# A change to a kernel

A Trainium2 kernel in raw Bass. Each change is traced through the code before it is run; then its result is given, and at the end why.

## The inputs

From the reference program:

~~~python
kernel_name = 'mk_decoder_postln_d1_seqx_r8_4bc967'
~~~

The reference program's inputs, by name, type and shape:

~~~text
x: float32 [32, 64, 512]
ctx_4096: float32 [32, 64, 512]
L0_xattn_Wq: float32 [512, 64]
L0_xattn_Wk: float32 [512, 64]
L0_xattn_Wv: float32 [512, 64]
L0_xattn_Wo: float32 [64, 512]
L0_xattn_bo: float32 [64]
L0_xattn_g: float32 [1, 64, 1]
L0_ffn_w_gate: float32 [1376, 512]
L0_ffn_w_up: float32 [1376, 512]
L0_ffn_w_down: float32 [512, 1376]
~~~

## The kernel

This version passes the check below. Parts that the changes do not touch are left out, as marked.

~~~python
import itertools
import math
from contextlib import ExitStack
import concourse.bass as bass
from concourse import mybir
from concourse.bass import ds
ALU = mybir.AluOpType
ACT = mybir.ActivationFunctionType
F32 = mybir.dt.float32
BF16 = mybir.dt.bfloat16
FP8 = mybir.dt.float8e4
I32 = mybir.dt.int32
X = mybir.AxisListType.X
P = 128
class Chain:
# ... lines 16 to 18 left out
    def link(self, ins, alone=False):
        self.count = self.count + 1
        ins.then_inc(self.sem, 1)
        if alone:
            self.wait_alone(self.eng, self.sem, self.before_loop + self.count)
        else:
            self.eng.wait_ge(self.sem, self.before_loop + self.count)
# ... lines 26 to 34 left out
def decoder_kernel(nc, x, ctx_in, Wq, Wk, Wv, Wo, bo, g, w_gate, w_up, w_down, out):
    B, C, L = x.shape
    HID, DIM = Wq.shape
    DH = DIM
    HEADS = HID // DH
    FFN = w_gate.shape[0]
    GRP = 32
    T = B * C // P
    NJ = HID // P
    NT = L // P
    KT = L // P
# ... lines 46 to 50 left out
    SCALE = float(DH) ** -0.5
    TINY = 2.0 ** math.floor(math.log2(1e-30))
    LG = L // 4
    CL = 8
    CHUNKS = LG // CL
    with ExitStack() as stack:
        def sb(name, shape, dt=F32):
            return stack.enter_context(nc.sbuf_tensor(name, shape, dt))
        def sem(name):
            return stack.enter_context(nc.semaphore(name))
        bank = [stack.enter_context(nc.psum_tensor(f"bank{i}", [P, 512], F32)) for i in range(8)]
        xt = sb("xt", [P, T, L])
        ident = sb("ident", [P, P])
        ident_bf = sb("ident_bf", [P, P], BF16)
        wg_area = sb("wg_area", [P, KT * FFN // 2])
        wgT = wg_area[:].bitcast(BF16).rearrange("p (k f) -> p k f", k=KT)
        wuT = sb("wuT", [P, KT, FFN], BF16)
# ... lines 68 to 74 stand in the diff
        st6 = sb("st6", [P, 6])
        mv = sb("mv", [P, 2])
        carrier = sb("carrier", [1, 16], I32)
        eps_tile = sb("eps_tile", [P, 1])
        vare = sb("vare", [P, 1])
        rstd = sb("rstd", [P, 1])
        AREA = 29264
        big = sb("big", [P, AREA])
        off = 0
        def cut(n):
            nonlocal off
            off += n
            assert off <= AREA
            return big[:, off - n:off]
# ... lines 89 to 104 left out
        wqn = wg_area[:, 0:NJ * 3 * C].rearrange("p (t c) -> p t c", t=NJ)
        wkn = wg_area[:, NJ * 3 * C:NJ * 6 * C].rearrange("p (t c) -> p t c", t=NJ)
        wvn = wg_area[:, NJ * 6 * C:NJ * 7 * C].rearrange("p (t c) -> p t c", t=NJ)
        won = wg_area[0:C, NJ * 7 * C:NJ * 7 * C + HID]
        woT = wg_area[:, NJ * 7 * C + HID:NJ * 8 * C + HID].rearrange("p (t c) -> p t c", t=NJ)
        off = 0
        EK = cut(2 * NJ * L).rearrange("p (b j n) -> p b j n", b=2, j=NJ)
        EQ = cut(2 * NT * HID).rearrange("p (b i h) -> p b i h", b=2, i=NT)
        ET = cut(NT * HID).rearrange("p (i h) -> p i h", i=NT)
        PTs = cut(NJ * L).rearrange("p (j n) -> p j n", j=NJ)
# ... lines 115 to 121 stand in the diff
        qmax = cut(2 * NT * HEADS).rearrange("p (b i h) -> p b i h", b=2, i=NT)
# ... lines 123 to 129 stand in the diff
        off = 0
        hs = cut(FFN)
        hh = cut(FFN)
        hy = cut(FFN)
        h8 = cut(FFN // 4).bitcast(FP8)
        hq = cut(FFN // 2).bitcast(BF16)
        hqT = cut(FT * P // 2).bitcast(BF16).rearrange("p (f t) -> p f t", f=FT)
        xy = cut(L)
        x8 = cut(L // 4).bitcast(FP8)
# ... lines 139 to 172 left out
        s.x1_ready = sem("x1_ready")
        s.x1s_ready = sem("x1s_ready")
        s.ctx_loaded = sem("ctx_loaded")
        s.klog_ready = sem("klog_ready")
        s.qlog_ready = sem("qlog_ready")
        s.k_max_ready = sem("k_max_ready")
        s.k_exp_done = sem("k_exp_done")
        s.q_shifted = sem("q_shifted")
        s.q_exp_done = sem("q_exp_done")
        s.q_rec_ready = sem("q_rec_ready")
        s.p_ready = sem("p_ready")
        s.ctxT_ready = sem("ctxT_ready")
        s.ctxT_copied = sem("ctxT_copied")
        s.kT_ready = sem("kT_ready")
        s.kT_copied = sem("kT_copied")
        s.at_ready = sem("at_ready")
        s.at_copied = sem("at_copied")
        s.gt_ready = sem("gt_ready")
        s.gt_copied = sem("gt_copied")
        s.pqT_ready = sem("pqT_ready")
        s.pqT_copied = sem("pqT_copied")
        s.y_ready = sem("y_ready")
        s.y_biased = sem("y_biased")
        s.y_squared = sem("y_squared")
        s.y_ss = sem("y_ss")
        s.y_normed = sem("y_normed")
        s.yT_ready = sem("yT_ready")
        s.x2_added = sem("x2_added")
        s.x2_ready = sem("x2_ready")
# ... lines 202 to 219 left out
        ctx_tok = ctx_in.rearrange("(t b) c l -> t (b c) l", b=2)
        out_tok = out.rearrange("(t b) c l -> t (b c) l", b=2)
        DN = L // P
        GU = 2 * FT
        ITEMS = DN + GU
        EARLY = 6
        carriers = itertools.cycle(range(16))
        def wait_alone(dve, semaphore, value):
            dve.wait_ge(semaphore, value)
# ... lines 229 to 234 stand in the diff
            return a.unsqueeze(2).to_broadcast([a.shape[0], n, GRP])
        block = stack.enter_context(nc.Block())
        @block.sync
        def _(sp):
            sp.dma_start(wqn[:, :, C:2 * C], Wq.rearrange("(t p) c -> p t c", p=P)).then_inc(s.small_loaded, 16)
            sp.dma_start(wkn[:, :, C:2 * C], Wk.rearrange("(t p) c -> p t c", p=P)).then_inc(s.small_loaded, 16)
            sp.dma_start(wvn, Wv.rearrange("(t p) c -> p t c", p=P)).then_inc(s.small_loaded, 16)
            sp.dma_start(won, Wo).then_inc(s.small_loaded, 16)
            sp.dma_start(bo_all[:], bo.rearrange("(a c) -> a c", a=1).to_broadcast([P, C])).then_inc(s.small_loaded, 16)
            for h in range(2):
                sp.dma_start(g8[C * h:C * h + C, :], g.rearrange("a c b -> (a c) b")).then_inc(s.small_loaded, 16)
            def load_w(slot, src):
                rows, cols = src.shape
                sp.dma_start(wst[0:rows, slot, 0:cols], src).then_inc(s.w_loaded[slot], 16)
# ... lines 249 to 255 left out
            sp.dma_start(xt[:], x_tok).then_inc(s.xt_loaded, 16)
# ... lines 257 to 259 left out
            with sp.Fori(0, FT - 1) as i:
                for w, src in enumerate((w_gate, w_up)):
                    sp.wait_ge(s.w_quantized, 2 * i + w + DN - 1)
                    load_w(w, src[ds(i * P, P), :])
            for w, src in enumerate((w_gate, w_up)):
                sp.wait_ge(s.w_quantized, ITEMS - 3 + w)
                load_w(w, src[(FT - 1) * P:FFN, :])
            sp.dma_start(ctxs, ctx_tok[0]).then_inc(s.ctx_loaded, 16)
            with sp.Fori(1, T) as t:
                sp.wait_ge(s.klog_ready, 8 * t)
                sp.wait_ge(s.ctxT_ready, t)
                sp.dma_start(ctxs, ctx_tok[t]).then_inc(s.ctx_loaded, 16)
# ... lines 272 to 276 left out
        def _(pool):
            ch = Chain(pool, s.pool_chain, wait_alone)
            ch.link(pool.memset(ident[:], 0.0))
            ch.link(pool.affine_select(out=ident[:], in_=ident[:], compare_op=ALU.not_equal, fill=1.0, base=0,
                                       pattern=[[-1, P]], channel_multiplier=1))
            pool.tensor_copy(ident_bf[:], ident[:]).then_inc(s.consts, 1)
# ... lines 283 to 291 left out
            def shift_w(q, slot, rows, cols):
                pool.wait_ge(s.w_scaled, q + 1)
                src = groups(wst[0:rows, slot, 0:cols])
                pool.tensor_tensor(src, src, spread(q_inv[0:rows, slot, 0:cols // GRP], cols // GRP),
# ... lines 296 to 307 left out
            for c in range(2):
                copy_q(c, c, True)
            with pool.Fori(1, CHUNKS // 2) as i:
                for k in range(2):
                    shift_w(2 * i + k + DN + EARLY - 2, k, P, L)
                    copy_q(2 * i + k, k)
            for w in range(2):
                shift_w(ITEMS - 2 + w, w, FR, L)
            def ln_rsqrt(n):
# ... lines 317 to 326 stand in the diff
                    e = EQ[:, par, i].rearrange("p (h d) -> p h d", d=DH)
                    r = qsum[:, par, HEADS * i:HEADS * (i + 1)].unsqueeze(2).to_broadcast([P, HEADS, DH])
                    pool.tensor_tensor(e, e, r, ALU.mult).then_inc(s.p_ready, 1)
            def norm_y(b, par):
                y = Ysb[:, :, C * par:C * par + C]
                pool.wait_ge(s.y_biased, b + 1)
                pool.tensor_tensor(Ysq, y, y, ALU.mult).then_inc(s.y_squared, 1)
# ... lines 334 to 356 stand in the diff
                pool.wait_ge(s.h_inv_ready, t + 1)
                pool.tensor_tensor(groups(hy), groups(hh), spread(hk[1], GH), ALU.mult).then_inc(s.hy_ready, 1)
            scale_h(0)
            with pool.Fori(1, T) as t:
                ch.enter(t - 1, 1)
                scale_h(t)
                ln_rsqrt(2 * T - 1 + t)
            ch.leave(T - 1)
            ln_rsqrt(3 * T - 1)
        @block.vector
        def _(dve):
            ch = Chain(dve, s.dve_chain, wait_alone)
            def group_scales(src, amax, inv, scale):
                ch.link(dve.tensor_reduce(amax, groups(src), X, ALU.max, apply_absolute_value=True))
                ch.link(dve.tensor_scalar(amax.bitcast(I32), amax.bitcast(I32), 0x7F800000, None, ALU.bitwise_and))
                ch.link(dve.tensor_scalar(scale, amax, TINY, 2.0 ** -7, ALU.max, ALU.mult))
                return dve.tensor_scalar(inv.bitcast(I32), scale.bitcast(I32), -1.0, float(254 << 23),
                                         ALU.mult, ALU.add)
            def to_fp8(o8, y):
                return dve.tensor_scalar(o8, y, 240.0, -240.0, ALU.min, ALU.max, saturate=False)
            def scale_w(q, slot, rows, cols, loaded):
                gr = cols // GRP
                dve.wait_ge(s.w_loaded[slot], loaded)
                group_scales(wst[0:rows, slot, 0:cols],
                             *(a[0:rows, slot, 0:gr] for a in (q_amax, q_inv, q_scale))).then_inc(s.w_scaled, 1)
            def quantize_w(q, slot, rows, cols, first=False):
                gr = cols // GRP
                wait_alone(dve, s.w_shifted, q + 1)
                ch.link(to_fp8(w8[0:rows, slot, 0:cols], wst[0:rows, slot, 0:cols]), alone=True)
                if not first:
                    wait_alone(dve, s.w_transposed, q - 1)
                dve.tensor_tensor(groups(wbf[0:rows, slot, 0:cols]), groups(w8[0:rows, slot, 0:cols]),
                                  spread(q_scale[0:rows, slot, 0:gr], gr), ALU.mult).then_inc(s.w_quantized, 1)
# ... lines 390 to 403 left out
            def shift_scores(c, k):
                dve.wait_ge(s.scores_ready, c + 1)
                scores = bank[k][:, 0:CL * B].rearrange("p (l m) -> p l m", m=B)
                ch.link(dve.tensor_reduce(s_max[:, k], scores, X, ALU.max))
                dve.tensor_tensor(sc[:, k], scores, s_max[:, k].unsqueeze(2).to_broadcast([P, CL, B]),
                                  ALU.subtract).then_inc(s.scores_shifted, 1)
            def probs(c, k, first=False):
                dve.wait_ge(s.exp_ready, c + 1)
                ch.link(dve.tensor_reduce(s_sum[:, k], sc[:, k], X, ALU.add))
                ch.link(dve.reciprocal(s_sum[:, k], s_sum[:, k]))
                ch.link(dve.tensor_tensor(sc[:, k], sc[:, k], s_sum[:, k].unsqueeze(2).to_broadcast([P, CL, B]),
# ... lines 415 to 419 left out
            def add_msg(c, k):
                for a in range(2):
                    dve.wait_ge(s.msg_ready, 2 * c + a + 1)
                    m = bank[4 + 2 * k + a][:].rearrange("p (l h tj) -> p h tj l", l=CL // 2, h=2)
                    for h in range(2):
                        rows = slice(C * h, C * h + C)
                        r = xt[rows].rearrange("p t (j l) -> p (t j) l", j=4)[:, :, ds(c * CL + a * (CL // 2), CL // 2)]
                        last = dve.scalar_tensor_tensor(out=r, in0=r, scalar=2.0, in1=m[rows, h],
                                                        op0=ALU.mult, op1=ALU.add)
# ... lines 429 to 433 left out
            def turn(i):
                for k in range(2):
                    c = 2 * i + k
                    h = c + EARLY - 2
                    shift_scores(c, k)
                    quantize_w(DN + h, k, P, L)
                    add_msg(c - 2, k)
                    probs(c, k)
                    last = isinstance(i, int) and k == 1
                    scale_w(DN + h + 1, 1 - k, FR if last else P, L, 16 * (DN // 2 + EARLY // 2) + 16 * i + 16 * k)
            with dve.Fori(1, CHUNKS // 2 - 1) as i:
                ch.enter(i - 1, 16)
                turn(i)
            ch.leave(CHUNKS // 2 - 2)
            turn(CHUNKS // 2 - 1)
            scale_w(ITEMS - 1, 1, FR, L, gu_loaded(GU - 1))
            add_msg(CHUNKS - 2, 0)
            quantize_w(ITEMS - 2, 0, FR, L)
# ... lines 452 to 526 stand in the diff
                ch.link(dve.tensor_tensor(groups(xy), groups(xt[:, t, :]), spread(xk[1], GX), ALU.mult), alone=True)
                ch.link(to_fp8(x8, xy), alone=True)
                if not isinstance(t, int):
                    wait_alone(dve, s.xqT_ready, t)
                dve.tensor_tensor(groups(xqb), groups(x8), spread(xk[2], GX), ALU.mult).then_inc(s.xq_ready, 1)
            def hidden(t):
                for c, (c0, w) in enumerate(CH):
                    dve.wait_ge(s.silu_ready, NC * t + c + 1)
                    if c == 0 and not isinstance(t, int):
# ... lines 536 to 540 left out
            def quantize_h(t):
                wait_alone(dve, s.hy_ready, t + 1)
                ch.link(to_fp8(h8, hy), alone=True)
                if not isinstance(t, int):
# ... lines 545 to 547 left out
            def result(t):
                dve.wait_ge(s.down_ready, t + 1)
                ch.link(dve.tensor_tensor(yo, xt[:, t, :], bank[7][:], ALU.add), alone=True)
                layernorm(2 * T + t, xo, yo, stored=16 * t).then_inc(s.out_ready, 1)
            quantize_x(0)
            hidden(0)
            with dve.Fori(1, T) as t:
                ch.enter(t - 1, 12)
# ... lines 556 to 559 left out
            ch.leave(T - 1)
# ... lines 561 to 563 left out
        def _(act):
            def copy(dst, src):
                return act.activation(dst, src, ACT.Copy)
            for w, dst in enumerate((WqT, WkT)):
                for par in range(2):
                    act.wait_ge(s.proj_transposed, 2 * w + par + 1)
                    copy(dst[:, par], bank[4 + 2 * w + par][:]).then_inc(s.proj_copied, 1)
            act.wait_ge(s.wo_transposed, 1)
# ... lines 572 to 578 stand in the diff
                src = bank[2 + w][:].bitcast(BF16)[:, 0:KT * P].rearrange("p (k r) -> p k r", k=KT)
                copy((wgT, wuT)[w][:, :, r0], src[:, :, 0:rows]).then_inc(s.w_copied, 1)
            def copy_down(q, w):
                act.wait_ge(s.w_transposed, q + 1)
                lo = bank[2 * w][:].bitcast(BF16).rearrange("p (f o) -> p f o", o=P)
                hi = bank[2 * w + 1][:].bitcast(BF16).rearrange("p (f o) -> p f o", o=P)
                o0 = slice(P * q, P * q + P)
                copy(wdT[:, 0:8, o0], lo)
                copy(wdT[:, 8:FT - 1, o0], hi[:, 0:FT - 9])
                copy(wdT[0:FR, FT - 1, o0], hi[0:FR, FT - 9]).then_inc(s.w_copied, 1)
            for q in range(DN):
                copy_down(q, q % 2)
            for h in range(EARLY):
                copy_gu(DN + h, h % 2, P, slice(h // 2 * P, h // 2 * P + P))
            act.wait_ge(s.consts, 9)
            act.wait_ge(s.x_loaded, 16 * 6)
            def copy_x(c, k):
                for h in range(2):
                    rows = slice(C * h, C * h + C)
                    src = x64[rows].rearrange("c n (j l) -> c n j l", j=2)[:, :, :, ds(c * CL, CL)]
                    last = copy(xs[rows, k, :, 2 * h:2 * h + 2].rearrange("c l j n -> c n j l"), src)
                last.then_inc(s.xs_ready, 1)
            def turn(i, copies=True):
                for k in range(2):
                    c = 2 * i + k
                    act.wait_ge(s.scores_shifted, c + 1)
                    act.activation(sc[:, k], sc[:, k], ACT.Exp, scale=float(C) ** -0.5).then_inc(s.exp_ready, 1)
                    if copies:
                        act.wait_ge(s.scores_ready, c + 1)
                        copy_x(c + 2, k)
                    late = not (isinstance(i, int) and i == 0)
                    if late:
                        copy_gu(c + DN + EARLY - 2, k, P, ds((i + EARLY // 2 - 1) * P, P))
                    act.wait_ge(s.pT_ready, c + 1)
                    if late:
                        act.wait_ge(s.msg_ready, 2 * c - 2)
                    for j in range(4):
                        rows = slice(B * j, B * j + B)
                        last = copy(pd[rows, k, :, :, :, j], pT[rows, k].rearrange("p l (t h) -> p l h t", h=2))
                    last.then_inc(s.pd_ready, 1)
            copy_x(0, 0)
            copy_x(1, 1)
            turn(0)
            with act.Fori(1, CHUNKS // 2 - 1) as i:
                turn(i)
# ... lines 624 to 673 stand in the diff
                for c, (c0, w) in enumerate(CH):
                    act.wait_ge(s.gu_ready, NC * t + c + 1)
                    if not isinstance(t, int):
                        act.wait_ge(s.h_ready, NC * t + c + 1 - NC)
                    act.activation(hs[:, c0:c0 + w], bank[1 + c][:, 0:w], ACT.Silu).then_inc(s.silu_ready, 1)
            def copy_h(t):
                act.wait_ge(s.hT_ready, 2 * t + 1)
                src = bank[0][:].bitcast(BF16).rearrange("p (f n) -> p f n", n=P)
                copy(hqT[:, 0:6], src[:, 0:6]).then_inc(s.hT_copied, 1)
                act.wait_ge(s.hT_ready, 2 * t + 2)
                copy(hqT[:, 6:FT - 1], src[:, 0:FT - 7])
                copy(hqT[0:FR, FT - 1], src[0:FR, FT - 7]).then_inc(s.hT_copied, 1)
# ... lines 686 to 691 left out
        def _(pe):
            pe.wait_ge(s.consts, 9)
            pe.wait_ge(s.small_loaded, 16 * 7)
            for w, src in enumerate((wqn, wkn)):
                for par in range(2):
                    for j in range(NJ):
                        last = pe.transpose(bank[4 + 2 * w + par][:, P * j:P * j + P],
                                            src[:, j, C - C * par:3 * C - C * par], ident[:])
                    last.then_inc(s.proj_transposed, 1)
            pe.wait_ge(s.proj_copied, 4)
            for j in range(NJ):
                last = pe.transpose(bank[4][:, C * j:C * j + C], won[:, P * j:P * j + P], ident[0:C, 0:C])
            last.then_inc(s.wo_transposed, 1)
            pe.wait_ge(s.wo_copied, 1)
# ... lines 706 to 712 stand in the diff
                pe.wait_ge(s.w_copied, q - 1)
                o = bank[2 + w][:].bitcast(BF16)
                for k in range(KT):
                    last = pe.transpose(o[:, P * k:P * k + rows], wbf[0:rows, w, P * k:P * k + P],
                                        ident_bf[0:rows, 0:rows])
                last.then_inc(s.w_transposed, 1)
            def transpose_down(q, w):
                pe.wait_ge(s.w_quantized, q + 1)
# ... lines 721 to 753 left out
            def turn(i, ahead=True):
                early = isinstance(i, int) and i == 0
                for k in range(2):
                    c = 2 * i + k
                    if ahead:
                        scores(c + 2, k)
                    if not early:
                        transpose_gu(c + DN + EARLY - 2, k, P)
                    messages(c, k, early)
            pe.wait_ge(s.b_copied, 2)
            for c in range(2):
                scores(c, c, True)
            turn(0)
            with pe.Fori(1, CHUNKS // 2 - 1) as i:
                turn(i)
            turn(CHUNKS // 2 - 1, False)
            for w in range(2):
# ... lines 771 to 833 stand in the diff
                    for j in range(NJ):
# ... lines 835 to 859 stand in the diff
                    pe.wait_ge(s.x2_ready, T)
                o = bank[0][:].bitcast(BF16)
                for k in range(KT):
                    last = pe.transpose(o[:, P * k:P * k + P], xqb[:, P * k:P * k + P], ident_bf[:])
                last.then_inc(s.xqT_ready, 1)
                pe.wait_ge(s.xqT_copied, t + 1)
                for c, (c0, w) in enumerate(CH):
                    if not isinstance(t, int):
# ... lines 868 to 872 left out
            def down(t, next_t):
# ... lines 874 to 884 left out
                if not (isinstance(t, int) and t == 0):
# ... lines 886 to 911 left out
~~~

## The check

Each version is built for the chip and then run in the instruction-level simulator with its race detector on. The run must end, and the outputs must be finite and agree with the reference within bounds. A version can fail by a data race, a semaphore race, a deadlock, NaN or inf, wrong values, a read of memory that it has not written, or a refusal by the build. The simulator fills memory that was never written with NaN and refuses most reads of bytes that still belong to an earlier tile. The race detector takes semaphore waits and drains, with what follows from them, as order. Queue order serves between TensorE's matmuls and transposes, except in the row-tile case below; on another engine it does not order a compute instruction's write after an earlier compute instruction's read, whatever the distance. It also counts as data races, when nothing orders them, two engines on one PSUM bank and 32-partition quadrant, reads included; two matmuls from different row tiles of one tiling mode into one bank and quadrant; and two Pool instructions in which different Q7 cores both read or both write the same 16 partitions, the cores being counted from each operand's start partition. A wait on an engine's compute instruction covers its earlier compute instructions. Most reads of SBUF or PSUM bytes last written under another tensor's name are refused, padding included.

## Change 1, to the kernel above

~~~diff
--- before.py
+++ after.py
@@ -68,7 +68,7 @@
         wdT = sb("wdT", [P, FT, L], BF16)
         WqT = sb("WqT", [P, 2, HID])
         WkT = sb("WkT", [P, 2, HID])
-        Bs = sb("Bs", [C, NJ, P])
+        Bs = sb("Bs", [P, NJ, P])
         bo_all = sb("bo_all", [P, C])
         g8 = sb("g8", [P, 1])
         minus_half = sb("minus_half", [P, 4])
@@ -115,7 +115,7 @@
         x1s = cut(L)
         ctxs = big[:, ctx_at:ctx_at + L]
         ctxT = cut(NT * P).rearrange("p (i c) -> p i c", i=NT)
-        ATs = cut(HID)[0:C, :]
+        ATs = cut(HID)
         GTs = cut(NJ * C).rearrange("p (j o) -> p j o", j=NJ)
         Ysb = cut(NT * P).rearrange("p (i o) -> p i o", i=NT)
         Ysq = cut(NT * C).rearrange("p (i o) -> p i o", i=NT)
@@ -123,7 +123,7 @@
         qsum = cut(2 * NT * HEADS).rearrange("p (b n) -> p b n", b=2)
         kneg = cut(2 * NJ).rearrange("p (b n) -> p b n", b=2)
         ksum = cut(2 * NJ).rearrange("p (b n) -> p b n", b=2)
-        krec = cut(NJ)
+        krec = cut(2 * NJ).rearrange("p (b n) -> p b n", b=2)
         yss = cut(NT)
         yrn = cut(NT)
         assert off <= ctx_at
@@ -229,6 +229,10 @@
             if not isinstance(value, int):
                 k = next(carriers)
                 dve.memset(carrier[:, k:k + 1], 0)
+        def x1_index(t):
+            return 1 if isinstance(t, int) and t == 0 else 2 * t
+        def x2_index(t):
+            return 2 * T - 2 if isinstance(t, int) and t == T - 1 else 2 * t + 1
         def groups(a):
             return a.rearrange("p (g k) -> p g k", k=GRP)
         def spread(a, n):
@@ -317,10 +321,6 @@
                 pool.wait_ge(s.ln_var, n + 1)
                 ch.link(pool.tensor_tensor(vare[:], mv[:, 1:2], eps_tile[:], ALU.add))
                 pool.tensor_tensor(rstd[:], vare[:], minus_half[:, 0:1], ALU.pow).then_inc(s.ln_rstd, 1)
-            def ln1(t, n):
-                ln_rsqrt(n)
-                pool.wait_ge(s.x1_ready, t + 1)
-                pool.tensor_copy(x1s, xt[:, t, :]).then_inc(s.x1s_ready, 1)
             def norm_p(b, par):
                 pool.wait_ge(s.q_rec_ready, b + 1)
                 for i in range(NT):
@@ -334,23 +334,33 @@
                 pool.wait_ge(s.y_ss, b + 1)
                 ch.link(pool.tensor_tensor(yrn, yss, minus_half[:], ALU.pow))
                 pool.tensor_tensor(y, y, yrn.unsqueeze(2).to_broadcast([P, NT, C]), ALU.mult).then_inc(s.y_normed, 1)
-            ln1(0, 0)
+            def slot(b, par, t, front=True, y=True):
+                if y:
+                    norm_y(b - 1, 1 - par)
+                if par == 0:
+                    if not (isinstance(t, int) and t == T - 1):
+                        ln_rsqrt(x1_index(t))
+                    if y:
+                        ln_rsqrt(x2_index(t))
+                    if not (isinstance(t, int) and t == T - 1):
+                        pool.wait_ge(s.qlog_ready, 8 * t + 8)
+                        pool.wait_ge(s.x1_ready, t + 2)
+                        pool.tensor_copy(x1s, xt[:, t + 1, :]).then_inc(s.x1s_ready, 1)
+                if front:
+                    norm_p(b + 1, 1 - par)
+            ln_rsqrt(0)
+            pool.wait_ge(s.x1_ready, 1)
+            pool.tensor_copy(x1s, xt[:, 0, :]).then_inc(s.x1s_ready, 1)
             norm_p(0, 0)
-            def turn(t):
-                norm_p(2 * t + 1, 1)
-                norm_y(2 * t, 0)
-                pool.wait_ge(s.qlog_ready, 8 * t + 8)
-                ln1(t + 1, 2 * t + 1)
-                norm_p(2 * t + 2, 0)
-                norm_y(2 * t + 1, 1)
-                ln_rsqrt(2 * t + 2)
-            turn(0)
+            slot(0, 0, 0, y=False)
+            slot(1, 1, 0)
             with pool.Fori(1, T - 1) as t:
                 ch.enter(t - 1, 4)
-                turn(t)
+                slot(2 * t, 0, t)
+                slot(2 * t + 1, 1, t)
             ch.leave(T - 2)
-            norm_p(2 * T - 1, 1)
-            norm_y(2 * T - 2, 0)
+            slot(2 * T - 2, 0, T - 1)
+            slot(2 * T - 1, 1, T - 1, front=False)
             norm_y(2 * T - 1, 1)
             ln_rsqrt(2 * T - 1)
             def scale_h(t):
@@ -452,75 +462,111 @@
             quantize_w(ITEMS - 1, 1, FR, L)
             add_msg(CHUNKS - 1, 1)
             dve.wait_ge(s.msg_added, 2 * CHUNKS)
-            def layernorm(n, dst, src, stored=0):
+            def ln_stats(src):
                 ch.link(dve.bn_stats(st6[:], src), alone=True)
                 dve.bn_aggr(mv[:], st6[:]).then_inc(s.ln_var, 1)
+            def ln_apply(n, dst, src, stored=0):
                 if not isinstance(stored, int) or stored:
                     dve.wait_ge(s.out_stored, stored)
                 dve.wait_ge(s.ln_rstd, n + 1)
                 return dve.tensor_scalar(dst, src, mv[:, 0:1], rstd[:], ALU.subtract, ALU.mult)
-            def front(b, par):
-                def q_sum(i):
-                    dve.wait_ge(s.q_exp_done, 4 * b + i + 1)
-                    ch.link(dve.tensor_reduce(qsum[:, par, HEADS * i:HEADS * (i + 1)],
-                                              EQ[:, par, i].rearrange("p (h d) -> p h d", d=DH), X, ALU.add))
-                for i in range(4):
-                    dve.wait_ge(s.klog_ready, 4 * b + i + 1)
-                    dve.tensor_reduce(kneg[:, par, i:i + 1], bank[i % 2][:], X, ALU.max,
-                                      negate=True).then_inc(s.k_max_ready, 1)
-                    dve.wait_ge(s.qlog_ready, 4 * b + i + 1)
-                    q = bank[4 + i % 2][:].rearrange("p (h d) -> p h d", d=DH)
-                    ch.link(dve.tensor_reduce(qmax[:, par, i], q, X, ALU.max))
-                    if i == 0 and not (isinstance(b, int) and b < 2):
-                        dve.wait_ge(s.pqT_ready, 4 * b - 4)
-                    dve.tensor_tensor(EQ[:, par, i].rearrange("p (h d) -> p h d", d=DH), q,
-                                      qmax[:, par, i].unsqueeze(2).to_broadcast([P, HEADS, DH]),
-                                      ALU.subtract).then_inc(s.q_shifted, 1)
-                    if i:
-                        q_sum(i - 1)
-                q_sum(3)
+            def layernorm(n, dst, src, stored=0):
+                ln_stats(src)
+                return ln_apply(n, dst, src, stored)
+            def maxima(b, par, i):
+                dve.wait_ge(s.klog_ready, 4 * b + i + 1)
+                dve.tensor_reduce(kneg[:, par, i:i + 1], bank[i % 2][:], X, ALU.max,
+                                  negate=True).then_inc(s.k_max_ready, 1)
+                dve.wait_ge(s.qlog_ready, 4 * b + i + 1)
+                q = bank[4 + i % 2][:].rearrange("p (h d) -> p h d", d=DH)
+                ch.link(dve.tensor_reduce(qmax[:, par, i], q, X, ALU.max))
+                if i == 0 and not (isinstance(b, int) and b < 2):
+                    dve.wait_ge(s.pqT_ready, 4 * b - 4)
+                dve.tensor_tensor(EQ[:, par, i].rearrange("p (h d) -> p h d", d=DH), q,
+                                  qmax[:, par, i].unsqueeze(2).to_broadcast([P, HEADS, DH]),
+                                  ALU.subtract).then_inc(s.q_shifted, 1)
+            def q_sum(b, par, i):
+                dve.wait_ge(s.q_exp_done, 4 * b + i + 1)
+                ch.link(dve.tensor_reduce(qsum[:, par, HEADS * i:HEADS * (i + 1)],
+                                          EQ[:, par, i].rearrange("p (h d) -> p h d", d=DH), X, ALU.add))
+            def q_recs(b, par):
                 dve.reciprocal(qsum[:, par], qsum[:, par]).then_inc(s.q_rec_ready, 1)
-            def back(b, par, t):
+            def bias_y(b, par):
+                dve.wait_ge(s.y_ready, b + 1)
+                dve.tensor_tensor(Ysb[:, :, C * par:C * par + C],
+                                  bank[6][:, 0:NT * C].rearrange("p (i o) -> p i o", o=C),
+                                  bo_all[:].unsqueeze(1).to_broadcast([P, NT, C]), ALU.add).then_inc(s.y_biased, 1)
+            def sum_y(b):
+                dve.wait_ge(s.y_squared, b + 1)
+                ch.link(dve.tensor_reduce(yss, Ysq, X, ALU.add))
+                dve.tensor_scalar(yss, yss, 1e-24, None, ALU.max).then_inc(s.y_ss, 1)
+            def scale_g(b, par):
                 dve.wait_ge(s.k_exp_done, 4 * b + 4)
-                ch.link(dve.reciprocal(krec, ksum[:, par]))
+                ch.link(dve.reciprocal(krec[:, par], ksum[:, par]))
                 dve.wait_ge(s.gt_ready, b + 1)
                 gt = bank[7][:].rearrange("p (j h o) -> p j h o", j=NJ, h=2)
                 for h in range(2):
                     rows = slice(C * h, C * h + C)
-                    dve.tensor_tensor(GTs[rows], gt[rows, :, h], krec[rows].unsqueeze(2).to_broadcast([C, NJ, C]),
+                    dve.tensor_tensor(GTs[rows], gt[rows, :, h],
+                                      krec[rows, par].unsqueeze(2).to_broadcast([C, NJ, C]),
                                       ALU.mult).then_inc(s.gt_copied, 1)
-                dve.wait_ge(s.y_ready, b + 1)
-                dve.tensor_tensor(Ysb[:, :, C * par:C * par + C],
-                                  bank[6][:, 0:NT * C].rearrange("p (i o) -> p i o", o=C),
-                                  bo_all[:].unsqueeze(1).to_broadcast([P, NT, C]), ALU.add).then_inc(s.y_biased, 1)
-                dve.wait_ge(s.y_squared, b + 1)
-                ch.link(dve.tensor_reduce(yss, Ysq, X, ALU.add))
-                dve.tensor_scalar(yss, yss, 1e-24, None, ALU.max).then_inc(s.y_ss, 1)
-            def x2(t, n):
+            def add_y(t):
                 dve.wait_ge(s.yT_ready, t + 1)
                 dve.scalar_tensor_tensor(out=xt[:, t, :], in0=bank[7][:], scalar=g8[:, 0:1], in1=xt[:, t, :],
                                          op0=ALU.mult, op1=ALU.add).then_inc(s.x2_added, 1)
                 wait_alone(dve, s.x2_added, t + 1)
-                layernorm(n, xt[:, t, :], xt[:, t, :]).then_inc(s.x2_ready, 1)
+                ln_stats(xt[:, t, :])
+            def slot(b, par, t, front=True, y=True):
+                even, after = par == 0, not (isinstance(t, int) and t == T - 1)
+                f, fp = b + 1, 1 - par
+                if y:
+                    bias_y(b - 1, fp)
+                if even and after:
+                    ln_stats(xt[:, t + 1, :])
+                if front:
+                    maxima(f, fp, 0)
+                if y:
+                    sum_y(b - 1)
+                if front:
+                    maxima(f, fp, 1)
+                    q_sum(f, fp, 0)
+                if even and after:
+                    ln_apply(x1_index(t), xt[:, t + 1, :], xt[:, t + 1, :]).then_inc(s.x1_ready, 1)
+                if front:
+                    maxima(f, fp, 2)
+                    q_sum(f, fp, 1)
+                if even and y:
+                    add_y(t - 1)
+                if front:
+                    maxima(f, fp, 3)
+                    q_sum(f, fp, 2)
+                if even and y:
+                    ln_apply(x2_index(t), xt[:, t - 1, :], xt[:, t - 1, :]).then_inc(s.x2_ready, 1)
+                scale_g(b, par)
+                if front:
+                    q_sum(f, fp, 3)
+                    q_recs(f, fp)
             dve.wait_ge(s.g8_ready, 1)
             layernorm(0, xt[:, 0, :], xt[:, 0, :]).then_inc(s.x1_ready, 1)
-            front(0, 0)
-            def turn(t):
-                front(2 * t + 1, 1)
-                back(2 * t, 0, t)
-                layernorm(2 * t + 1, xt[:, t + 1, :], xt[:, t + 1, :]).then_inc(s.x1_ready, 1)
-                front(2 * t + 2, 0)
-                back(2 * t + 1, 1, t)
-                x2(t, 2 * t + 2)
-            turn(0)
+            maxima(0, 0, 0)
+            for i in range(1, NT):
+                maxima(0, 0, i)
+                q_sum(0, 0, i - 1)
+            q_sum(0, 0, NT - 1)
+            q_recs(0, 0)
+            slot(0, 0, 0, y=False)
+            slot(1, 1, 0)
             with dve.Fori(1, T - 1) as t:
                 ch.enter(t - 1, 22)
-                turn(t)
+                slot(2 * t, 0, t)
+                slot(2 * t + 1, 1, t)
             ch.leave(T - 2)
-            front(2 * T - 1, 1)
-            back(2 * T - 2, 0, T - 1)
-            back(2 * T - 1, 1, T - 1)
-            x2(T - 1, 2 * T - 1)
+            slot(2 * T - 2, 0, T - 1)
+            slot(2 * T - 1, 1, T - 1, front=False)
+            bias_y(2 * T - 1, 1)
+            sum_y(2 * T - 1)
+            add_y(T - 1)
+            ln_apply(2 * T - 1, xt[:, T - 1, :], xt[:, T - 1, :]).then_inc(s.x2_ready, 1)
             def quantize_x(t):
                 dve.wait_ge(s.x2_ready, t + 1)
                 ch.link(group_scales(xt[:, t, :], *xk))
@@ -572,7 +618,7 @@
             copy(woT, bank[4][:, 0:NJ * C].rearrange("p (t c) -> p t c", t=NJ)).then_inc(s.wo_copied, 1)
             act.wait_ge(s.b_ready, 1)
             for h in range(2):
-                act.activation(Bs[:, :, C * h:C * h + C], bank[5 + h][0:C, 0:NJ * C].rearrange("p (j o) -> p j o", j=NJ),
+                act.activation(Bs[:, :, C * h:C * h + C], bank[5 + h][:, 0:NJ * C].rearrange("p (j o) -> p j o", j=NJ),
                                ACT.Copy, scale=SCALE).then_inc(s.b_copied, 1)
             def copy_gu(q, w, rows, r0):
                 act.wait_ge(s.w_transposed, q + 1)
@@ -624,50 +670,63 @@
             turn(CHUNKS // 2 - 1, False)
             for w in range(2):
                 copy_gu(ITEMS - 2 + w, w, FR, slice((FT - 1) * P, FFN))
-            def front(b, par):
-                late = not (isinstance(b, int) and b < 2)
-                for i in range(4):
-                    act.wait_ge(s.k_max_ready, 4 * b + i + 1)
-                    if i == 0 and late:
-                        act.wait_ge(s.kT_ready, 4 * b - 4)
-                        act.wait_ge(s.gt_copied, 2 * b - 2)
-                    act.activation(EK[:, par, i], bank[i % 2][:], ACT.Exp, bias=kneg[:, par, i:i + 1],
-                                   accum_out=ksum[:, par, i:i + 1]).then_inc(s.k_exp_done, 1)
-                    act.wait_ge(s.q_shifted, 4 * b + i + 1)
-                    act.activation(EQ[:, par, i], EQ[:, par, i], ACT.Exp).then_inc(s.q_exp_done, 1)
-            def back(b, par, t):
+            def exps(b, par, i):
+                act.wait_ge(s.k_max_ready, 4 * b + i + 1)
+                if i == 0 and not (isinstance(b, int) and b < 2):
+                    act.wait_ge(s.kT_ready, 4 * b - 4)
+                    act.wait_ge(s.gt_copied, 2 * b - 2)
+                act.activation(EK[:, par, i], bank[i % 2][:], ACT.Exp, bias=kneg[:, par, i:i + 1],
+                               accum_out=ksum[:, par, i:i + 1]).then_inc(s.k_exp_done, 1)
+                act.wait_ge(s.q_shifted, 4 * b + i + 1)
+                act.activation(EQ[:, par, i], EQ[:, par, i], ACT.Exp).then_inc(s.q_exp_done, 1)
+            def copy_k(b, i):
+                act.wait_ge(s.kT_ready, 4 * b + i + 1)
+                if i == 0 and not (isinstance(b, int) and b == 0):
+                    act.wait_ge(s.at_ready, b)
+                copy(ET[:, i], bank[2 + i % 2][:]).then_inc(s.kT_copied, 1)
+            def copy_p(b, j):
+                act.wait_ge(s.pqT_ready, 4 * b + j + 1)
+                if j == 0 and not (isinstance(b, int) and b == 0):
+                    act.wait_ge(s.y_ready, b)
+                copy(PTs[:, j], bank[2 + j % 2][:]).then_inc(s.pqT_copied, 1)
+            def slot(b, par, t, front=True):
                 late = not (isinstance(b, int) and b == 0)
+                f, fp = b + 1, 1 - par
+                rows = slice(C * par, C * par + C)
+                for i in range(2):
+                    copy_k(b, i)
+                if front:
+                    exps(f, fp, 0)
                 if par == 0:
                     act.wait_ge(s.ctxT_ready, t + 1)
                     if late:
                         act.wait_ge(s.at_ready, 2 * t)
                     copy(ctxT, bank[7][:].rearrange("p (i c) -> p i c", i=NT)).then_inc(s.ctxT_copied, 1)
-                for i in range(4):
-                    act.wait_ge(s.kT_ready, 4 * b + i + 1)
-                    if i == 0 and late:
-                        act.wait_ge(s.at_ready, b)
-                    copy(ET[:, i], bank[2 + i % 2][:]).then_inc(s.kT_copied, 1)
+                if front:
+                    exps(f, fp, 1)
+                for i in range(2, 4):
+                    copy_k(b, i)
+                if front:
+                    exps(f, fp, 2)
                 act.wait_ge(s.at_ready, b + 1)
                 if late:
                     act.wait_ge(s.gt_ready, b)
-                copy(ATs, bank[6][0:C, :]).then_inc(s.at_copied, 1)
-                for j in range(4):
-                    act.wait_ge(s.pqT_ready, 4 * b + j + 1)
-                    if j == 0 and late:
-                        act.wait_ge(s.y_ready, b)
-                    copy(PTs[:, j], bank[2 + j % 2][:]).then_inc(s.pqT_copied, 1)
-            front(0, 0)
-            def turn(t):
-                front(2 * t + 1, 1)
-                back(2 * t, 0, t)
-                front(2 * t + 2, 0)
-                back(2 * t + 1, 1, t)
-            turn(0)
+                copy(ATs[rows], bank[6][rows, :]).then_inc(s.at_copied, 1)
+                for j in range(2):
+                    copy_p(b, j)
+                if front:
+                    exps(f, fp, 3)
+                for j in range(2, 4):
+                    copy_p(b, j)
+            for i in range(NT):
+                exps(0, 0, i)
+            slot(0, 0, 0)
+            slot(1, 1, 0)
             with act.Fori(1, T - 1) as t:
-                turn(t)
-            front(2 * T - 1, 1)
-            back(2 * T - 2, 0, T - 1)
-            back(2 * T - 1, 1, T - 1)
+                slot(2 * t, 0, t)
+                slot(2 * t + 1, 1, t)
+            slot(2 * T - 2, 0, T - 1)
+            slot(2 * T - 1, 1, T - 1, front=False)
             def silu(t):
                 act.wait_ge(s.xqT_ready, t + 1)
                 copy(xqT, bank[0][:].bitcast(BF16)[:, 0:L].rearrange("p (k n) -> p k n", k=KT)).then_inc(s.xqT_copied, 1)
@@ -706,7 +765,9 @@
             for h in range(2):
                 rows = slice(C * h, C * h + C)
                 for j in range(NJ):
-                    last = pe.matmul(bank[5 + h][0:C, C * j:C * j + C], wvn[rows, j], woT[rows, j], start=True, stop=True)
+                    for up in range(2):
+                        last = pe.matmul(bank[5 + h][C * up:C * up + C, C * j:C * j + C], wvn[rows, j], woT[rows, j],
+                                         start=True, stop=True)
             last.then_inc(s.b_ready, 1)
             def transpose_gu(q, w, rows):
                 pe.wait_ge(s.w_quantized, q + 1)
@@ -771,63 +832,44 @@
                 transpose_gu(ITEMS - 2 + w, w, FR)
             pe.wait_ge(s.w_copied, ITEMS)
             pe.wait_ge(s.msg_added, 2 * CHUNKS)
-            def front(b, par, t):
-                late = not (isinstance(b, int) and b == 0)
-                if par == 0:
+            def logits(b, par, t, i):
+                late = i >= 2 or not (isinstance(b, int) and b == 0)
+                if i == 0 and par == 0:
                     pe.wait_ge(s.ctx_loaded, 16 * t + 16)
-                for i in range(4):
-                    if late or i >= 2:
-                        pe.wait_ge(s.k_exp_done, 4 * b + i - 1)
-                    pe.matmul(bank[i % 2][:], WkT[:, par, P * i:P * i + P], ctxs, start=True, stop=True
-                              ).then_inc(s.klog_ready, 1)
-                    if i == 0 and par == 0:
-                        pe.wait_ge(s.x1s_ready, t + 1)
-                    if late or i >= 2:
-                        pe.wait_ge(s.q_shifted, 4 * b + i - 1)
-                    pe.matmul(bank[4 + i % 2][:], x1s[:, P * i:P * i + P], WqT[:, par], start=True, stop=True
-                              ).then_inc(s.qlog_ready, 1)
-            def back(b, par, t):
-                late = not (isinstance(b, int) and b == 0)
-                if par == 0:
-                    if late:
-                        pe.wait_ge(s.x2_added, t)
-                    for i in range(NT):
-                        last = pe.transpose(bank[7][:, P * i:P * i + P], ctxs[:, P * i:P * i + P], ident[:])
-                    last.then_inc(s.ctxT_ready, 1)
-                pe.wait_ge(s.k_exp_done, 4 * b + 4)
+                if late:
+                    pe.wait_ge(s.k_exp_done, 4 * b + i - 1)
+                pe.matmul(bank[i % 2][:], WkT[:, par, P * i:P * i + P], ctxs, start=True, stop=True
+                          ).then_inc(s.klog_ready, 1)
+                if i == 0 and par == 0:
+                    pe.wait_ge(s.x1s_ready, t + 1)
+                if late:
+                    pe.wait_ge(s.q_shifted, 4 * b + i - 1)
+                pe.matmul(bank[4 + i % 2][:], x1s[:, P * i:P * i + P], WqT[:, par], start=True, stop=True
+                          ).then_inc(s.qlog_ready, 1)
+            def transpose_k(b, par, i):
+                if i == 0:
+                    pe.wait_ge(s.k_exp_done, 4 * b + 4)
+                if i >= 2:
+                    pe.wait_ge(s.kT_copied, 4 * b + i - 1)
+                elif not (isinstance(b, int) and b == 0):
+                    pe.wait_ge(s.pqT_copied, 4 * b + i - 1)
+                for j in range(NJ):
+                    last = pe.transpose(bank[2 + i % 2][:, P * j:P * j + P], EK[:, par, j, P * i:P * i + P], ident[:])
+                last.then_inc(s.kT_ready, 1)
+            def transpose_p(b, par, j):
+                if j >= 2:
+                    pe.wait_ge(s.pqT_copied, 4 * b + j - 1)
+                else:
+                    pe.wait_ge(s.kT_copied, 4 * b + j + 3)
+                if j == 0:
+                    pe.wait_ge(s.p_ready, 4 * b + 4)
                 for i in range(NT):
-                    if i >= 2:
-                        pe.wait_ge(s.kT_copied, 4 * b + i - 1)
-                    elif late:
-                        pe.wait_ge(s.pqT_copied, 4 * b + i - 1)
-                    for j in range(NJ):
-                        last = pe.transpose(bank[2 + i % 2][:, P * j:P * j + P], EK[:, par, j, P * i:P * i + P], ident[:])
-                    last.then_inc(s.kT_ready, 1)
-                pe.wait_ge(s.ctxT_copied, t + 1)
-                if late:
-                    pe.wait_ge(s.y_biased, b)
-                for i in range(NT):
-                    pe.wait_ge(s.kT_copied, 4 * b + i + 1)
-                    last = pe.matmul(bank[6][0:C, :], ctxT[:, i, C * par:C * par + C], ET[:, i],
-                                     start=(i == 0), stop=(i == NT - 1))
-                last.then_inc(s.at_ready, 1)
-                for j in range(NJ):
-                    if j >= 2:
-                        pe.wait_ge(s.pqT_copied, 4 * b + j - 1)
-                    else:
-                        pe.wait_ge(s.kT_copied, 4 * b + j + 3)
-                    if j == 0:
-                        pe.wait_ge(s.p_ready, 4 * b + 4)
-                    for i in range(NT):
-                        last = pe.transpose(bank[2 + j % 2][:, P * i:P * i + P], EQ[:, par, i, P * j:P * j + P], ident[:])
-                    last.then_inc(s.pqT_ready, 1)
-                pe.wait_ge(s.at_copied, b + 1)
-                if par == 1:
-                    pe.wait_ge(s.gt_copied, 2 * b)
-                for j in range(NJ):
-                    last = pe.matmul(bank[7][:, P * j:P * j + P], ATs[:, P * j:P * j + P], Bs[:, j],
-                                     start=True, stop=True)
-                last.then_inc(s.gt_ready, 1)
+                    last = pe.transpose(bank[2 + j % 2][:, P * i:P * i + P], EQ[:, par, i, P * j:P * j + P], ident[:])
+                last.then_inc(s.pqT_ready, 1)
+            def a_product(b, t, i):
+                pe.wait_ge(s.kT_copied, 4 * b + i + 1)
+                return pe.matmul(bank[6][:], ctxT[:, i], ET[:, i], start=(i == 0), stop=(i == NT - 1))
+            def y_product(b):
                 pe.wait_ge(s.gt_copied, 2 * b + 2)
                 pe.wait_ge(s.pqT_copied, 4 * b + 4)
                 for i in range(NT):
@@ -835,25 +877,70 @@
                         last = pe.matmul(bank[6][:, C * i:C * i + C], PTs[:, j, P * i:P * i + P], GTs[:, j],
                                          start=(j == 0), stop=(j == NJ - 1))
                 last.then_inc(s.y_ready, 1)
-            def turn_y(t):
+            def transpose_y(t):
                 pe.wait_ge(s.y_normed, 2 * t + 2)
                 for i in range(NT):
                     last = pe.transpose(bank[7][:, P * i:P * i + P], Ysb[:, i], ident[:])
                 last.then_inc(s.yT_ready, 1)
-            front(0, 0, 0)
-            def turn(t):
-                front(2 * t + 1, 1, t)
-                back(2 * t, 0, t)
-                front(2 * t + 2, 0, t + 1)
-                back(2 * t + 1, 1, t)
-                turn_y(t)
-            turn(0)
+            def slot(b, par, t, front=True, y=True):
+                f, fp = b + 1, 1 - par
+                ft = t if par == 0 else t + 1
+                rows = slice(C * par, C * par + C)
+                for i in range(2):
+                    transpose_k(b, par, i)
+                if y:
+                    y_product(b - 1)
+                if front:
+                    logits(f, fp, ft, 0)
+                if par == 0:
+                    if y:
+                        pe.wait_ge(s.gt_copied, 2 * b)
+                    for i in range(NT):
+                        last = pe.transpose(bank[7][:, P * i:P * i + P], ctxs[:, P * i:P * i + P], ident[:])
+                    last.then_inc(s.ctxT_ready, 1)
+                if front:
+                    logits(f, fp, ft, 1)
+                if par == 0:
+                    pe.wait_ge(s.ctxT_copied, t + 1)
+                if y:
+                    pe.wait_ge(s.y_biased, b)
+                for i in range(2):
+                    a_product(b, t, i)
+                for i in range(2, 4):
+                    transpose_k(b, par, i)
+                if front:
+                    logits(f, fp, ft, 2)
+                for i in range(2, 4):
+                    last = a_product(b, t, i)
+                last.then_inc(s.at_ready, 1)
+                for j in range(2):
+                    transpose_p(b, par, j)
+                if par == 0 and y:
+                    transpose_y(t - 1)
+                if front:
+                    logits(f, fp, ft, 3)
+                for j in range(2, 4):
+                    transpose_p(b, par, j)
+                pe.wait_ge(s.at_copied, b + 1)
+                if par == 0 and y:
+                    pe.wait_ge(s.x2_added, t)
+                if par == 1:
+                    pe.wait_ge(s.gt_copied, 2 * b)
+                for j in range(NJ):
+                    last = pe.matmul(bank[7][:, P * j:P * j + P], ATs[rows, P * j:P * j + P], Bs[rows, j],
+                                     start=True, stop=True)
+                last.then_inc(s.gt_ready, 1)
+            for i in range(NT):
+                logits(0, 0, 0, i)
+            slot(0, 0, 0, y=False)
+            slot(1, 1, 0)
             with pe.Fori(1, T - 1) as t:
-                turn(t)
-            front(2 * T - 1, 1, T - 1)
-            back(2 * T - 2, 0, T - 1)
-            back(2 * T - 1, 1, T - 1)
-            turn_y(T - 1)
+                slot(2 * t, 0, t)
+                slot(2 * t + 1, 1, t)
+            slot(2 * T - 2, 0, T - 1)
+            slot(2 * T - 1, 1, T - 1, front=False)
+            y_product(2 * T - 1)
+            transpose_y(T - 1)
             def gate_up(t):
                 pe.wait_ge(s.xq_ready, t + 1)
                 if isinstance(t, int):
~~~

### Trace

1. Hunks, in diff order.
   - `Bs` goes from C to P partitions. `ATs` keeps its width on all partitions. `krec` is doubled by parity.
   - `x1_index` and `x2_index` are new.
   - Pool: `ln1` and `turn` become `slot`, which moves `norm_y`, `ln_rsqrt`, the `x1s` copy and `norm_p`.
   - DVE: `front`/`back`/`x2` are split into `maxima`, `q_sum`, `bias_y`, `sum_y`, `scale_g`, `add_y` and a split layernorm.
   - ACT: the `Bs` copy covers all partitions. `exps`, `copy_k` and `copy_p` interleave, and `ATs[rows]` is parity dependent.
   - PE: the B product is written twice (`up`). `logits`, `transpose_k`, `a_product`, `y_product` and `transpose_y` interleave over banks 0-7.

2. Sizes. `2*C = P` gives C=64, and `rows = slice(B*j, B*j+B)` for four j suggests B=32, so T=16. HID=L=512 and NJ=NT=4. `Bs` costs the same bytes per partition. `krec` adds 4 floats. `ctx_at` stands in unprinted lines; growth of 16 bytes gives no ground for a refusal.

3. B product. For h=0 the operands are rows 0-63 into bank 5 at partitions 0 and 64; for h=1, rows 64-127 into bank 6. Do two row tiles meet in one bank? No: each bank sees one row tile and two column tiles. Each group is a single start matmul, so the zero region of the Trainium skill's PSUM page clears no open sum. ACT reads all 128 partitions after `b_ready`, so both halves of `Bs` are written before use. PE waits `b_copied` 2.

4. A product. `ctxT[:, i]` is 128x128, so bank 6 gets both channel halves. ACT copies the half `C*par`, the same batch as the old lhsT slice. `ATs[rows]` and `Bs[rows, j]` share base partition 0 or 64. Even and odd gt products use different row tiles into bank 7, but the odd one waits `gt_copied, 2*b`, and the even slot waits the same before its ctx transposes. DVE's read of the previous gt, and so that gt's completion, lies between. The bank 6 group stays open while PE writes banks 2, 3, 0 or 1 only, so its bits survive.

5. Layernorm numbering. DVE order of `ln_stats`: n=0; slot 0 x1 of tile 1, n=1; slot 2 x1 of tile 2, n=2, then `add_y(0)`, n=3. At t=14: 28 and 29. At t=15 only x2: 30 = 2T-2. The tail gives 31 = 2T-1. The functions give 1; 2,3; 28,29; 30. Pool takes them in the same order.

6. Shared `mv` and `rstd`. Can `add_y`'s `bn_aggr` overwrite `mv` while x1's apply reads it? `q_sum` links follow the apply, and `wait_alone(dve, s.x2_added, t + 1)` covers it. Pool's next `rstd` write waits on that `bn_aggr`'s `ln_var`. Pool's earlier reads of `mv` and `vare` are covered by DVE's `ln_rstd` wait in the apply.

7. Chain constants. DVE per loop trip: 8 maxima, 8 q_sum, 2 sum_y, 2 scale_g, 2 bn_stats = 22, matching `ch.enter(t - 1, 22)`. Pool: 2 norm_y + 2 ln_rsqrt = 4.

8. Banks 2 and 3. `transpose_k(b,0)` waits `pqT_copied` 4b-1, the j=2 copy of b-1 from bank 2; i=1 waits 4b. i=2 waits `kT_copied` 4b+1. `transpose_p` j=0 waits 4b+3, j=1 waits 4b+4, j=2 waits `pqT_copied` 4b+1. All match.

9. Banks 6 and 7 in slot 2 (b=2, t=1). `y_product(1)` waits `gt_copied` 4 and follows the previous slot's `at_copied` 2. `a_product` waits `y_biased` 2. Bank 7: ctx transposes after `gt_copied` 4; `ctxT_copied` 2 is waited before `transpose_y(0)`; gt waits `x2_added` 1, which is `add_y(0)`. Slot 0 has no y part and its bank 7 read is closed by `ctxT_copied` 1. After the last slot, `y_product(31)` waits `gt_copied` 64, so `transpose_y(15)` is safe.

10. SBUF reuse. `EQ` for f waits `pqT_ready` 4f-4, the end of block f-2. `EK` and `ksum` wait `kT_ready` 4f-4 and `gt_copied` 2f-2. `ET` waits `at_ready` b, `PTs` waits `y_ready` b. `GTs` of b is written after `bias_y(b-1)` waited `y_ready` b. `ctxT` waits `at_ready` 2t. `Ysb`'s even half is rewritten in slot 2t+1, after DVE's `yT_ready` t in slot 2t. `yss` and `Ysq` are ordered through `y_squared` and the next `y_biased`. `yrn`'s rewrite follows `y_ss`, which follows Pool's next `y_squared`, so the earlier multiply is covered.

11. `x1s` and `ctxs`. Pool's copy waits `qlog_ready` 8t+8, the end of block 2t+1. The odd slot's logits of block 2t+2 wait `x1s_ready` (t+1)+1 = t+2. SP reloads `ctxs` after `klog_ready` 8t and `ctxT_ready` t, both reached in slot 2t-2 past its ctx transposes. The tile is consumed next in slot 2t-1.

12. Can the new order lock, in even slot b=2t? PE issues k transposes 0 and 1, then y(b-1), whose `gt_copied` came from the previous slot. DVE biases y; Pool squares it, having finished `norm_p(b)`. Logits 0 and 1 feed maxima and exps. `sum_y` precedes maxima 1 and frees Pool's norm and x1 rsqrt. Logits 2 need exps 0 only. `copy_k` 2 and 3 follow exps 1.
   `add_y(t-1)` precedes maxima 3; PE issues `transpose_y` before logits 3, needing `y_normed` 2t = b, already on Pool's path. Pool's x2 rsqrt waits that `add_y`, then `qlog_ready` 8t+8 needs logits 3, which wait on block f's first two exponentials and shifts. ACT's at copy precedes exps 3; gt follows p transposes 2 and 3. `scale_g` waits gt, not `q_sum` 3. No cycle.

13. Odd slot and edges. Logits 0 need `x1s_ready` t+2, made by Pool in the even slot without odd-slot work. Slot 1 exps for f=2 wait `kT_ready` 4 and `gt_copied` 2, both from slot 0. Slot 31 has no front on any engine, and Pool's last two calls match DVE's tail.

14. Waits before pointer-scalar ops. In the slots, `add_y` and `ln_apply` now follow a link's wait plus their own. The unchanged `stored` path in `result` already puts two register waits ahead of the same `tensor_scalar`. After the first, each `bn_stats` follows an instruction or `wait_alone`. For `scalar_tensor_tensor` the builder's behaviour is not settled by the printed lines, and no fault follows.

15. Forecast. The riskiest access is bank 7's triple use in an even slot, closed by `gt_copied` 2b, `ctxT_copied` t+1 and `x2_added` t. Counts, parities and orders traced close everywhere, so a pass is expected, with residual risk in the unprinted lines and the long wait graph.

Verdict before the run: it passes the check (chance of passing: 87 in 100).

### Result

The version passed the check.

## Why change 1 passed

A near version failed with a data race:

~~~text
RaceCondition: Single-core race (core 0)
WRITE(big) without proper synchronization with prior op READ(big) which is PE instruction #819, but this WRITE is only synchronized with PE instructions through #813.
Prior Instruction I-2471 :  PE Matmult out=[dt.float32@bank2_set+256:[[512, 128], [1, 128]]] in=[dt.float32@ident_set:[[128, 128], [1, 128]], dt.float32@big_set+1024:[[29264, 128], [1, 128]]] start_tensor_calc=True stop_tensor_calc=True is_transpose=True tile_size=(128, 128) tile_position=(0, 0) 
[cut]
~~~

From that version to this one:

~~~diff
--- before.py
+++ after.py
@@ -230,4 +230,8 @@
                 k = next(carriers)
                 dve.memset(carrier[:, k:k + 1], 0)
+        def x1_index(t):
+            return 1 if isinstance(t, int) and t == 0 else 2 * t
+        def x2_index(t):
+            return 2 * T - 2 if isinstance(t, int) and t == T - 1 else 2 * t + 1
         def groups(a):
             return a.rearrange("p (g k) -> p g k", k=GRP)
@@ -335,9 +339,8 @@
                     norm_y(b - 1, 1 - par)
                 if par == 0:
-                    if front:
-                        if not (isinstance(t, int) and t == T - 1):
-                            ln_rsqrt(2 * t + 1)
+                    if not (isinstance(t, int) and t == T - 1):
+                        ln_rsqrt(x1_index(t))
                     if y:
-                        ln_rsqrt(2 * t)
+                        ln_rsqrt(x2_index(t))
                     if not (isinstance(t, int) and t == T - 1):
                         pool.wait_ge(s.qlog_ready, 8 * t + 8)
@@ -529,5 +532,5 @@
                     q_sum(f, fp, 0)
                 if even and after:
-                    ln_apply(2 * t + 1, xt[:, t + 1, :], xt[:, t + 1, :]).then_inc(s.x1_ready, 1)
+                    ln_apply(x1_index(t), xt[:, t + 1, :], xt[:, t + 1, :]).then_inc(s.x1_ready, 1)
                 if front:
                     maxima(f, fp, 2)
@@ -539,5 +542,5 @@
                     q_sum(f, fp, 2)
                 if even and y:
-                    ln_apply(2 * t, xt[:, t - 1, :], xt[:, t - 1, :]).then_inc(s.x2_ready, 1)
+                    ln_apply(x2_index(t), xt[:, t - 1, :], xt[:, t - 1, :]).then_inc(s.x2_ready, 1)
                 scale_g(b, par)
                 if front:
@@ -845,4 +848,6 @@
                           ).then_inc(s.qlog_ready, 1)
             def transpose_k(b, par, i):
+                if i == 0:
+                    pe.wait_ge(s.k_exp_done, 4 * b + 4)
                 if i >= 2:
                     pe.wait_ge(s.kT_copied, 4 * b + i - 1)
~~~

The easiest place to break is block 0's first k transpose. It reads `EK[:, par, j, P * i:P * i + P]` for all four j, so all four exponentials must be complete. `logits(0, 0, 0, 3)` waits only for `k_exp_done` 2 and `q_shifted` 2, and for b=0, i=0 the bank waits are skipped. Only `pe.wait_ge(s.k_exp_done, 4 * b + 4)` orders that read after the exponentials; the old `back` held the same wait.

The near version lacks it. Its message names PE #819: a transpose into `bank2_set+256` from `big_set+1024`, which is par 0, j=2, i=0. The racing write is cut off; likely it is ACT's `exps(0, 0, 2)`. Counting back from #819, the k logits of i=2 are #813, exactly where the write's order ends, through `klog_ready` and `k_max_ready`.

Later blocks would also be ordered by the `pqT_copied` 4b-1 wait, because ACT's `copy_p` j=2 follows `exps` 3 of the next block (not run without the wait).

The deciding rule, from the check's text, is that semaphore waits make order, and a wait on a compute instruction covers that engine's earlier compute instructions.

On a chip. No chip run of this version is shown, and a pass in the simulator leaves that open.

The trace in hindsight. The forecast was right. Steps 5, 7, 9 and 11 close layernorm numbering, chain counts, bank 7 and `ctxs`, but no step tests the first read of `EK` against its writes; step 10 takes only the overwrite and step 8 only the banks. Step 4 is false in "banks 2, 3, 0 or 1 only": `logits` i=2 writes banks 0 and 4, so the set is 2, 3, 0, 4; bank 6 still stays untouched. Step 12 is false in "Logits 2 need exps 0 only": they also wait `q_shifted` 4f+1. Steps 2, 14 and 15 lean on left-out lines or builder behaviour; the pass settles those doubts for the check.

To carry over. When a software pipeline is split into per-tile helpers, check for each wait of the removed block that the first, unprimed trip still has it, especially where one consumer step reads every tile of a multi-step producer.
